# A change to a kernel

A Trainium2 kernel in raw Bass. Each change is traced through the code before it is run; then its result is given, and at the end why.

## The inputs

From the reference program:

~~~python
kernel_name = 'mk_seq_postln_d1_jaxref_r8_bf8921'
_drawn_inputs = setup_inputs
def setup_inputs(seed: int=0):
    np.random.seed(seed)
    _w = jnp.asarray
    def _L0_attn_setup():
        import jax, jax.numpy as jnp
        import numpy as np
        DIM = 128
        HEADS = 16
        DIM_HEAD = 64
        key = jax.random.key(seed)
        ks = jax.random.split(key, 6)
        inner = HEADS * DIM_HEAD
        s = lambda fan_in: 1.0 / np.sqrt(fan_in)
        return {'x': jax.random.normal(ks[0], (4, 512, DIM), dtype=jnp.float32), 'W_qkv': jax.random.normal(ks[1], (DIM, inner * 3), dtype=jnp.float32) * s(DIM), 'W_f': jax.random.normal(ks[2], (DIM_HEAD, DIM_HEAD), dtype=jnp.float32) * s(DIM_HEAD), 'b_f': jax.random.normal(ks[3], (DIM_HEAD,), dtype=jnp.float32) * 0.01, 'W_out': jax.random.normal(ks[4], (inner, DIM), dtype=jnp.float32) * s(inner), 'b_out': jax.random.normal(ks[5], (DIM,), dtype=jnp.float32) * 0.01}
    _L0_attn_in = _L0_attn_setup()
    def _L0_ffn_setup():
        import jax, jax.numpy as jnp
        import numpy as np
        NUM_EXPERTS = 8
        TOP_K = 2
        key = jax.random.key(seed)
        ks = jax.random.split(key, 6)
        B, S, D, F = (2, 256, 128, 512)
        E = NUM_EXPERTS
        sd = 1.0 / np.sqrt(D)
        sf = 1.0 / np.sqrt(F)
        return {'x': jax.random.normal(ks[0], (B, S, D), dtype=jnp.float32), 'gate_w': jax.random.normal(ks[1], (E, D), dtype=jnp.float32) * sd, 'w1': jax.random.uniform(ks[2], (F, E, D), dtype=jnp.float32, minval=-sd, maxval=sd), 'b1': jax.random.uniform(ks[3], (E, F), dtype=jnp.float32, minval=-sd, maxval=sd), 'w2': jax.random.uniform(ks[4], (D, E, F), dtype=jnp.float32, minval=-sf, maxval=sf), 'b2': jax.random.uniform(ks[5], (E, D), dtype=jnp.float32, minval=-sf, maxval=sf)}
    _L0_ffn_in = _L0_ffn_setup()
    _d = {'L0_attn_x': _L0_attn_in['x'], 'L0_attn_W_qkv': _L0_attn_in['W_qkv'], 'L0_attn_W_f': _L0_attn_in['W_f'], 'L0_attn_b_f': _L0_attn_in['b_f'], 'L0_attn_W_out': _L0_attn_in['W_out'], 'L0_attn_b_out': _L0_attn_in['b_out'], 'L0_ffn_gate_w': _L0_ffn_in['gate_w'], 'L0_ffn_w1': _L0_ffn_in['w1'], 'L0_ffn_b1': _L0_ffn_in['b1'], 'L0_ffn_w2': _L0_ffn_in['w2'], 'L0_ffn_b2': _L0_ffn_in['b2']}
    _x0 = _d['L0_attn_x']
    _d['L0_attn_x'] = jax.random.normal(jax.random.fold_in(jax.random.key(seed), 1), (8, 512, 128), dtype=_x0.dtype)
    del _x0
    return _d
def setup_inputs(seed=0):
    import zlib
    import numpy as np
    out = dict(_drawn_inputs(seed))
    spreads = {}
    factors = {'L0_attn_b_f': 8.0, 'L0_attn_b_out': 4.464, 'L0_ffn_b1': 7.025, 'L0_ffn_b2': 4.959}
    for name, (base, spread) in spreads.items():
        noise = np.random.default_rng([zlib.crc32(name.encode()), seed]).standard_normal(out[name].shape)
        drawn = base * np.exp(spread * noise) if base else spread * noise
        out[name] = jnp.asarray(drawn.astype(out[name].dtype))
    for name, factor in factors.items():
        out[name] = (out[name] * factor).astype(out[name].dtype)
    return out
~~~

## The kernel

This version passes the check below. Parts that the changes do not touch are left out, as marked.

~~~python
from contextlib import ExitStack
import numpy as np
import concourse.bass as bass
from concourse import mybir
ALU = mybir.AluOpType
ACT = mybir.ActivationFunctionType
AX_X = mybir.AxisListType.X
F32 = mybir.dt.float32
F32R = mybir.dt.float32r
BF16 = mybir.dt.bfloat16
I32 = mybir.dt.int32
U32 = mybir.dt.uint32
ds = bass.ds
P = 128
D = 128
B, S = 8, 512
N = B * S
TILES = S // P
H, DH = 16, 64
HD = H * DH
CH = HD // P
E, F = 8, 512
FC = F // P
TOPK = 2
PIECES = TILES * TOPK
BLK = 256
NBLK = (N * TOPK + E * (BLK - 1)) // BLK
REGION = N + BLK
SAFE = 6
EARLY = -(-(SAFE * S * TOPK - E * (BLK - 1)) // BLK)
LATE = NBLK - EARLY
ERAS = (4, SAFE, B - 1, B)
def whole(batches):
    return (batches * S * TOPK + E * (BLK - 1)) // BLK
NEEDS = [max(EARLY + E, whole(4)) if g < 4 else whole(6) if g < 6 else whole(g + 1) for g in range(B)]
FETCH = {30: 0, 31: 1, 33: 2, 34: 3, 37: 4, 38: 5}
STAT_AT = {30: 0, 32: 1, 34: 2, 36: 3, 38: 4, 39: 5, 40: 6}
# ... lines 38 to 44 stand in the diff
LN_EPS = 1e-5
NORM_EPS = 1e-6
RSQRT_SEED = float(0x5F3759DF)
# ... lines 48 to 55 stand in the diff
                  ("first", E), ("block", NBLK), ("step", 16), ("turn", len(ERAS) * E), ("take", 2), ("spread", HD)):
    _C[_name] = (_at, _at + _n)
    _at += _n
C_COLS = _at
QUAD = 32
def shape_constants():
    c = np.zeros((P, C_COLS), np.float32)
    def put(name, value):
        lo, hi = _C[name]
        value = np.asarray(value, np.float32).reshape(-1, hi - lo)
        c[:len(value) if len(value) > 1 else P, lo:hi] = value
    p = np.arange(P)
    put("ident", np.eye(P))
    put("tri", p[:, None] < p[None, :])
    put("ones", np.ones((P, P)))
    put("mask", (p[:, None, None] // DH + 2 * np.arange(CH)[None, :, None] == np.arange(QUAD)[None, None, :] % H))
    put("iota", np.arange(E)[None])
    put("dest", TOPK * (B * TILES * p[:, None, None] + np.arange(B * TILES)[None, :, None]) + np.arange(TOPK)[None, None, :])
    put("first", (REGION * np.arange(E))[None])
    put("block", np.arange(NBLK)[None])
    put("step", (BLK * np.arange(16))[None])
# ... lines 77 to 84 left out
def program(nc, x, xT, wqkvT, wf, bf, wout, bout, gwT, w12, consts, out):
    ctx = ExitStack()
    with ctx:
        def sb(name, shape, dt=F32):
            return ctx.enter_context(nc.sbuf_tensor(name, shape, dt))
        def pb(name, shape, dt=F32):
            return ctx.enter_context(nc.psum_tensor(name, shape, dt))
        def sem(name):
            return ctx.enter_context(nc.semaphore(name))
        wb = nc.dram_tensor("expert_weights", [E, P, W_ROW], F32, kind="Internal").ap()
        xs = nc.dram_tensor("expert_rows", [XS_ROWS, ROW], F32, kind="Internal").ap()
        ys = nc.dram_tensor("expert_results", [TOPK * N, D], F32, kind="Internal").ap()
        cst = sb("cst", [P, _C["spread"][0]])
        def con(name, rows=P):
            lo, hi = _C[name]
            return cst[0:rows, lo:hi]
        x_raw = sb("x_raw", [P, B * TILES, D])
        xT_raw = sb("xT_raw", [P, N])
# ... lines 103 to 109 stand in the diff
        k_hi, k_lo = sb("k_hi", [P, TILES, HD], F32R), sb("k_lo", [P, TILES, HD], F32R)
        q_act = sb("q_act", [P, CH, S])
        gm = sb("gm", [P, HD])
        mixed = sb("mixed", [P, CH, D])
        kT = sb("kT", [P, KT_SLOTS, S])
        ksum = sb("ksum", [P, CH])
        qn = sb("qn", [P, 4, S])
        rows_2 = [sb(f"rows{i}", [P, TILES, TOPK, ROW]) for i in range(2)]
        zeros = sb("zeros", [P, BLK // P, ROW])
        warm = sb("warm", [P, 2])
        wfd = sb("wfd", [P, P])
        bf_col = sb("bf_col", [P, 1])
        bout_col = sb("bout_col", [P, 1])
        gw = sb("gw", [P, E])
        gwc = sb("gwc", [P, E])
        ones_b = sb("ones_b", [P, P], BF16)
        tri_b = sb("tri_b", [P, P], BF16)
        ksd = sb("ksd", [P, CH, QUAD])
        rn = sb("rn", [P, 2, S])
        r_hi, r_rest = sb("r_hi", [P, S], F32R), sb("r_rest", [P, S])
# ... lines 130 to 150 left out
        upto = sb("upto", [1, 5, E])
        run = [sb(f"run{i}", [1, 16 + len(ERAS) * E]) for i in range(2)]
        run_e = [sb(f"run_e{i}", [1, 16 + 2 * E]) for i in range(2)]
        taken = sb("taken", [1, 1 + 2 * E])
        share = sb("share", [1, 2 * E])
        left = sb("left", [1, len(ERAS) * E])
        at_row = sb("at_row", [1, len(ERAS) * E])
        jump = sb("jump", [1, len(ERAS) * E])
        endi = sb("endi", [1, E], I32)
        tab = sb("tab", [1, 3, NBLK])
        tabi = sb("tabi", [1, 2, NBLK], I32)
        wqkvT_sb = q_act[:, :, :].rearrange("p c s -> p (c s)")[:, 0:3 * HD].rearrange("p (c d) -> p c d", d=D)
        q_space = q_act[:, :, :].rearrange("p c s -> p (c s)")
        spread_raw = q_space[:, 3 * HD:4 * HD].rearrange("p (c d) -> p c d", d=P)
        woutd = x1[:, 0:2 * CH, :].rearrange("p (c a) d -> p c a d", a=2)
        zT = qn[:, 3, :]
        kT_space = kT[:, :, :].rearrange("p c s -> p (c s)")
# ... lines 168 to 180 stand in the diff
                for space, i in ((x1_space, 0), (x1_space, 1), (x1_space, 2), (x1_space, 3), (qn_space, 0), (qn_space, 1), (vo, 0), (vo, 1))]
        psA = pb("psA", [P, 2, 1024])
        psG = pb("psG", [P, 2, 512])
        psO = pb("psO", [P, 512])
        psS = pb("psS", [P, 512])
        bankA = [psA[:, i // 2, i % 2 * 512:(i % 2 + 1) * 512] for i in range(4)]
        psS_l = psS[:, 0:TILES * E].rearrange("p (t e) -> p t e", e=E)
        psO_z = psO[:, :].rearrange("p (t d) -> p t d", d=D)
        psS_c = psS[:, TILES * E:(2 * TILES + 1) * E].rearrange("p (t e) -> p t e", e=E)
        psX2 = [psG[:, 0, 0:BLK], psO[:, 0:BLK]]
        psH = [psA[:, v, :].rearrange("p (c s) -> p c s", c=FC) for v in range(2)]
        psY2 = [bank[:, 0:2 * D].rearrange("p (t d) -> p t d", d=D) for bank in (psG[:, 1, :], psS)]
        def bank_of(n):
            return n % 2 if n >= PAIRED else 0
        def before(n):
            return n if n <= PAIRED else n - 1
        in_c, in_fold, in_x0, in_x, in_small = (sem(n) for n in ("in_c", "in_fold", "in_x0", "in_x", "in_small"))
        cleared, zero_ready, filled = (sem(n) for n in ("cleared", "zero_ready", "filled"))
        cast, fold_pe, fold_hi, fold_lo, mean_pe, gwc_ready = (
            sem(n) for n in ("cast", "fold_pe", "fold_hi", "fold_lo", "mean_pe", "gwc_ready"))
        xT_h, xT_l, x_h, x_l = (sem(n) for n in ("xT_h", "xT_l", "x_h", "x_l"))
        kT_pe, kT_done, kr_pe, k_h, k_l, q_pe, q_done, g_pe, g_done, m_pe, m_first, m_second = (
            sem(n) for n in ("kT_pe", "kT_done", "kr_pe", "k_h", "k_l", "q_pe", "q_done", "g_pe", "g_done", "m_pe", "m_first", "m_second"))
        ksum_done, ks_done, n_pe, n_step, qn_done, o_pe, zT_done = (
            sem(n) for n in ("ksum_done", "ks_done", "n_pe", "n_step", "qn_done", "o_pe", "zT_done"))
# ... lines 206 to 213 stand in the diff
        warmed, ends, padded, filled_rows = sem("warmed"), sem("ends"), sem("padded"), sem("filled_rows")
        scattered_2 = [sem(f"scattered_{i}") for i in range(2)]
        scattered_last, cleared_row = [sem(f"scattered{o}") for o in (B - 2, B - 1)], sem("cleared_row")
        f_in, f_out = ([sem(f"{n}{g}") for g in range(B)] for n in ("f_in", "f_out"))
        f_sum, f_stats, f_ln, f_norm, f_norm_dve = (sem(n) for n in ("f_sum", "f_stats", "f_ln", "f_norm", "f_norm_dve"))
        f_last = [sem(f"f_last{h}") for h in range(2)]
        N_STEPS, LN_STEPS, ST_STEPS, ROUTE_STEPS = 3, 12, 2 * TILES, 22
        TOP_AT, HOT_AT = 10, 13
        class Steps:
            def __init__(self, eng, which, done):
                self.eng, self.which, self.n = eng, which, done
            def __call__(self, ins):
                ins.then_inc(self.which, 1)
                self.n = self.n + 1
            def wait(self):
                self.eng.wait_ge(self.which, self.n)
        def wait_alone(eng, which, value):
            eng.wait_ge(which, value)
            eng.nop(nofuse=True)
        block = ctx.enter_context(nc.Block())
        out_v = out.rearrange("b (t p) d -> p (b t) d", p=P)
        @block.sync
        def _(sp):
            wqkv_v = wqkvT.rearrange("(c p) d -> p c d", p=P)
            sp.dma_start(wqkvT_sb[:, CH:2 * CH, :], wqkv_v[:, CH:2 * CH, :]).then_inc(in_fold, 16)
            sp.dma_start(xT_raw[:, 0:S], xT[:, 0:S]).then_inc(in_x0, 16)
            sp.dma_start(wqkvT_sb[:, 0:CH, :], wqkv_v[:, 0:CH, :]).then_inc(in_fold_q, 16)
            x_v = x.rearrange("(t p) d -> p t d", p=P)
            sp.dma_start(wqkvT_sb[:, 2 * CH:, :], wqkv_v[:, 2 * CH:, :]).then_inc(in_fold_v, 16)
            sp.wait_ge(cleared, 2)
            wout_v = wout.rearrange("(c a p) n -> a p c n", a=2, p=DH)
            for a in range(2):
                sp.dma_start(woutd[DH * a:DH * a + DH, :, a, :], wout_v[a]).then_inc(in_fold_v, 16)
            sp.dma_start(x_raw[:, 0:TILES, :], x_v[:, 0:TILES, :]).then_inc(in_xr0, 16)
            sp.dma_start(spread_raw[:, :, :], consts[:, _C["spread"][0]:C_COLS].rearrange("p (c d) -> p c d", d=P)).then_inc(in_spread, 16)
            sp.dma_start(xT_raw[:, S:N], xT[:, S:]).then_inc(in_x, 16)
# ... lines 250 to 261 stand in the diff
                    sp.wait_ge(e_y, n - W_SLOTS + 1)
                sp.dma_start(w_raw[n % W_SLOTS], wb[ds(expert, 1), :, :].rearrange("a p n -> (a p) n")).then_inc(e_w[n % W_SLOTS], 16)
            def load_rows(n):
                first = sp.value_load(tabi[0:1, 1, n:n + 1], min_val=0, max_val=NOWHERE)
                sp.dma_start(xrow[n % ROW_SLOTS], xs[ds(first, BLK), :].rearrange("(c p) d -> p c d", p=P)).then_inc(e_x[n % ROW_SLOTS], 16)
            sp.wait_ge(table, 2)
            for which in scattered_2:
                sp.wait_ge(which, 16 * TILES * TOPK * SAFE // 2)
            for n in range(W_SLOTS):
                if n == 7:
                    sp.wait_ge(e_T, 1)
                load_rows(n)
                load_weights(n)
            y_v = ys.rearrange("(p t k) d -> p t k d", p=P, k=TOPK)
            def fetch(g):
                wait_stored(NEEDS[g])
                sp.dma_start(pair[g], y_v[:, g * TILES:(g + 1) * TILES, :, :]).then_inc(f_in[g], 16)
            def clear_end(ex):
                end = sp.value_load(endi[0:1, ex:ex + 1], min_val=ex * REGION, max_val=(ex + 1) * REGION - BLK)
                sp.dma_start(xs[ds(end, BLK), :].rearrange("(p f) c -> p (f c)", p=P),
# ... lines 282 to 285 left out
            for n in range(W_SLOTS, NBLK):
                if 11 <= n < 15:
                    if n == 11:
                        sp.wait_ge(ends, 1)
                    for ex in (2 * (n - 11), 2 * (n - 11) + 1):
                        clear_end(ex)
                if n == EARLY:
# ... lines 293 to 295 left out
                    for which in scattered_last:
                        sp.wait_ge(which, 16 * TILES * TOPK)
# ... lines 298 to 304 left out
            wait_stored(NBLK)
            for h in range(2):
                at = slice((B - 1) * TILES + 2 * h, (B - 1) * TILES + 2 * h + 2)
                sp.dma_start(pair[B - 1][:, 2 * h:2 * h + 2, :, :], y_v[:, at, :, :]).then_inc(f_last[h], 16)
# ... lines 309 to 313 left out
        def _(pool):
# ... lines 315 to 327 left out
            low(xT_lo[:, :], xT_raw[:, 0:S], xT_hi[:, :]).then_inc(xT_l, 1)
            for b in range(B + 1):
# ... lines 330 to 336 left out
                if b == B - 1:
                    pool.wait_ge(g_pe, 2 * b + 1)
                    scatter(b - 2, range(TILES, PIECES))
                if b + 1 < B:
                    pool.wait_ge(xT_h, b + 2)
                    low(xT_lo[:, :], xT_raw[:, (b + 1) * S:(b + 2) * S], xT_hi[:, :]).then_inc(xT_l, 1)
            def store(n):
                pool.wait_ge(e_y, n + 1)
                u, r = n % SLOTS, n % ROW_SLOTS
                for c in range(2):
                    pool.indirect_dma_start(ys, bass.IndirectOffsetOnAxis(ap=xrow[r][:, c, D:D + 1].bitcast(I32), axis=0),
                                            yrow[u][:, c, :], None, bounds_check=TOPK * N - 1, oob_is_err=False).then_inc(e_out[r], 16)
            pool.wait_ge(e_T, 4)
            scatter(B - 2, (TILES, TILES + 1))
            for n in range(NBLK):
# ... lines 352 to 357 left out
        def _(pe):
            mm = pe.matmul
            def three(outp, a_hi, a_lo, b_hi, b_lo, start=True, stop=True):
                mm(outp, a_hi, b_hi, start=start, stop=False)
                mm(outp, a_hi, b_lo, start=False, stop=False)
                return mm(outp, a_lo, b_hi, start=False, stop=stop)
            pe.wait_ge(in_fold, 48)
            for c in range(CH):
                last = mm(psA[:, 1, c * P:(c + 1) * P], wqkvT_sb[:, CH + c, :], wfd[:, :], start=True, stop=True)
# ... lines 367 to 370 left out
            mm(psS[:, 0:E], con("ones"), gw[:, :], start=True, stop=True).then_inc(mean_pe, 1)
            pe.wait_ge(in_fold_q, 16)
            for c in range(CH):
                last = mm(psG[:, c // 4, c % 4 * P:(c % 4 + 1) * P], wqkvT_sb[:, c, :], wfd[:, :], start=True, stop=True)
            last.then_inc(fold_pe, 1)
            def fold_values():
# ... lines 377 to 379 left out
                for cc in range(CH):
                    if cc == 4:
                        pe.wait_ge(fold_lo, 3)
                    last = mm((psO, psS, psG[:, 0, :], psG[:, 1, :])[cc // 2][:, cc % 2 * 256:(cc % 2 + 1) * 256],
# ... lines 384 to 386 left out
            def logits(p):
                pe.wait_ge(zT_done, p + 1)
                pe.wait_ge(route, ROUTE_STEPS * p)
                for j in range(TILES):
                    last = mm(psS_l[:, j, :], zT[:, j * P:(j + 1) * P], gwc[:, :], start=True, stop=True)
# ... lines 392 to 395 left out
            def ranks(o):
                pe.wait_ge(route, ROUTE_STEPS * o + HOT_AT)
                mm(psS_c[:, :, :], tri_b[:, :], hot_sum[:, :, :], start=True, stop=False)
                for j in range(TILES):
                    last = mm(psS_c[:, j + 1:, :], ones_b[:, :], hot_sum[:, j:j + 1, :].broadcast_to([P, TILES - j, E]),
                              start=False, stop=j == TILES - 1)
                last.then_inc(c_pe, 1)
            def attention(b):
                cur, prev, old = b < B, 1 <= b <= B, b >= 2
                p, o = b - 1, b - 2
                def keys(c):
# ... lines 407 to 412 left out
                    at = slice(c * P, (c + 1) * P)
                    three(bankA[c % 2], wk_hi[:, at], wk_lo[:, at], xT_hi[:, :], xT_lo[:, :]).then_inc(kT_pe, 1)
                def turn_keys(c):
# ... lines 416 to 424 left out
                    for t in range(TILES):
                        at = slice(t * P, (t + 1) * P)
                        last = pe.transpose(bankA[2 + c % 2][:, at], kT[:, (CH * b + c) % KT_SLOTS, at], con("ident"))
                    last.then_inc(kr_pe, 1)
                def spread_norm(c):
# ... lines 430 to 436 left out
                    mm(psG[:, c % 2, :], spread[:, c, :], r_hl[:, :], start=True, stop=True).then_inc(bc_pe, 1)
                def output(c):
# ... lines 439 to 444 left out
                    mm(psO[:, :], mixed[:, c, :], qn[:, c % 4, :], start=c == 0, stop=c == CH - 1).then_inc(o_pe, 1)
                def queries(c):
# ... lines 447 to 452 left out
                    at = slice(c * P, (c + 1) * P)
                    three(bankA[c % 4], wq_hi[:, at], wq_lo[:, at], xT_hi[:, :], xT_lo[:, :]).then_inc(q_pe, 1)
                def norms():
# ... lines 456 to 461 left out
                    for c in range(CH):
                        at = slice(c % 4 * QUAD, (c % 4 + 1) * QUAD)
                        last = mm(psG[at, 1, :], ksd[:, c, :], q_act[:, c, :], start=c < 4, stop=c >= 4, tile_position=(0, c % 4 * QUAD))
                    last.then_inc(n_pe, 1)
                def gram(h, tiles):
# ... lines 467 to 474 left out
                    cols = slice(h * 512, (h + 1) * 512)
                    for t in tiles:
                        last = three(psG[:, h, :], x_hi[:, t, :], x_lo[:, t, :], k_hi[:, t, cols], k_lo[:, t, cols],
                                     start=t == 0, stop=t == TILES - 1)
                    if tiles[-1] == TILES - 1:
                        last.then_inc(g_pe, 1)
                def mix(half):
                    pe.wait_ge(g_done, 2 * b + half + 1)
                    for i in range(H // 2):
                        h, a = half * H // 2 + i, i % 2
                        last = mm(bankA[2 + half][a * DH:(a + 1) * DH, i // 2 * D:(i // 2 + 1) * D], gm[:, h * DH:(h + 1) * DH],
                                  vo[:, h * D:(h + 1) * D], start=True, stop=True, tile_position=(0, a * DH))
# ... lines 487 to 507 left out
                        fold_values()
                    for c in range(CH // 2):
                        queries(c)
                    if prev:
                        logits(p)
                    for c in range(CH // 2, CH):
                        queries(c)
                    gram(0, (0, 1))
                    norms()
                    gram(0, (2, 3))
                    gram(1, (0, 1, 2, 3))
                    mix(0)
                    mix(1)
            for b in range(B + 1):
                attention(b)
            def turn_rows(n):
                pe.wait_ge(e_x[n % ROW_SLOTS], 16 * (n // ROW_SLOTS) + 16)
# ... lines 525 to 533 stand in the diff
            def choose(n):
                if n == 0:
                    pe.wait_ge(w2_in, 16)
                if n in (0, EARLY):
                    pe.wait_ge(table, 2 if n == 0 else 4)
                return pe.value_load(tabi[0:1, 0, n:n + 1], min_val=0, max_val=E - 1)
# ... lines 540 to 559 stand in the diff
                if n >= 1:
                    pe.wait_ge(e_y0, before(n))
                for t in range(2):
                    for c in range(FC):
                        last = mm(psY2[bank_of(n)][:, t, :], hT[v][:, c, t * P:(t + 1) * P], w2_all[:, ds(expert * (FC * D) + c * D, D)], start=c == 0, stop=c == FC - 1)
                last.then_inc(e_down, 1)
            for n in range(NBLK + 2):
                if n < NBLK:
                    turn_rows(n)
                if 1 <= n <= NBLK:
                    first_layer(n - 1)
                if n == 1:
                    logits(B - 1)
                if n >= 2:
                    second_layer(n - 2, expert)
                if 1 <= n <= NBLK:
                    expert = choose(n - 1)
# ... lines 577 to 579 left out
        def _(act):
            def hi(out_, in_, func=ACT.Copy, **kw):
                return act.activation(out_, in_, func, **kw)
# ... lines 583 to 593 left out
            hi(xT_hi[:, :], xT_raw[:, 0:S]).then_inc(xT_h, 1)
            for i, (to, src) in enumerate(((wk_hi[:, 0:512], psA[:, 1, 0:512]), (wk_hi[:, 512:], psA[:, 1, 512:]),
                                           (wq_hi[:, :], psG[:, :, :].rearrange("p a s -> p (a s)")))):
                act.wait_ge(fold_pe, i + 1)
                hi(to, src).then_inc(fold_hi, 1)
# ... lines 599 to 601 left out
            def fill(o):
# ... lines 603 to 605 left out
                hi(rows_2[o % 2][:, :, :, 0:D], x1[:, o * TILES:(o + 1) * TILES, None, :].broadcast_to([P, TILES, TOPK, D]), scale=0.5).then_inc(filled_rows, 1)
            def first_norm(p):
                act.wait_ge(ln_step, LN_STEPS * (p + 1))
                for j in range(TILES):
                    act.activation(x1[:, p * TILES + j, :], psO_z[:, j, :], ACT.Identity,
                                   bias=ln[:, 3, j:j + 1], scale=ln[:, 1, j:j + 1]).then_inc(x1_done, 1)
            def attention(b):
                cur, prev, old = b < B, 1 <= b <= B, b >= 2
                p, o = b - 1, b - 2
                def key(c):
# ... lines 616 to 620 left out
                    hi(kT[:, n % KT_SLOTS, :], bankA[c % 2], ACT.Relu, bias=bf_col[:, 0:1]).then_inc(kT_done, 1)
                def key_hi(c):
                    act.wait_ge(kr_pe, CH * b + c + 1)
                    if c == 0:
                        act.wait_ge(g_pe, 2 * b)
                    hi(k_hi[:, :, c * P:(c + 1) * P], bankA[2 + c % 2].rearrange("p (t d) -> p t d", d=P)).then_inc(k_h, 1)
                def query(c):
# ... lines 628 to 633 left out
                    hi(q_act[:, c, :], bankA[c % 4], ACT.Relu, bias=bf_col[:, 0:1]).then_inc(q_done, 1)
                if cur:
# ... lines 636 to 638 left out
                    act.wait_ge(g_pe, 2 * b)
                    hi(x_hi[:, :, :], x_raw[:, b * TILES:(b + 1) * TILES, :]).then_inc(x_h, 1)
                for c in range(CH):
                    if cur and c + 1 < CH:
                        key(c + 1)
                    if cur:
                        key_hi(c)
                    if old and c == 3:
                        exponents(o)
                    if old and c == 6:
                        fill(o)
                if cur:
                    for c in range(CH):
                        query(c)
                if cur:
                    if prev:
                        first_norm(p)
                    if b + 1 < B:
                        if b == 0:
# ... lines 658 to 663 stand in the diff
                            act.wait_ge(m_pe, 2 * b)
                        hi(gm[:, h * 512:(h + 1) * 512], psG[:, h, :]).then_inc(g_done, 1)
                    act.wait_ge(n_step, N_STEPS * (b + 1))
                    act.wait_ge(r_l, b)
                    hi(r_hi[:, :], rn[:, 1, :]).then_inc(r_h, 1)
                    hi(r_rest[:, :], rn[:, 1, :], scale=con("take")[:, 1:2]).then_inc(r_h, 1)
                    act.wait_ge(m_pe, 2 * b + 1)
                    act.wait_ge(o_pe, CH * b)
                    hi(mixed[:, 0:CH // 2, :], bankA[2].rearrange("p (c d) -> p c d", d=D)).then_inc(m_first, 1)
            for b in range(B + 1):
                attention(b)
            act.activation(warm[:, 1:2], zeros[:, 0, 0:1], ACT.Gelu_apprx_tanh).then_inc(warmed, 1)
            def last_norm(g):
                act.wait_ge(f_ln, LN_STEPS * (1 if g < 4 else 2 if g < 6 else g - 3))
                some = TILES if g < B - 1 else 2
                for t in range(some):
                    i = g * TILES + t
                    act.activation(pair[g][:, t, 1, :], pair[g][:, t, 0, :], ACT.Identity,
                                   bias=ln[:, 3, i:i + 1], scale=ln[:, 1, i:i + 1]).then_inc(f_norm, 1)
                act.wait_ge(f_norm, TILES * g + some)
                act.dma_start(out_v[:, g * TILES:g * TILES + some, :], pair[g][:, 0:some, 1, :]).then_inc(f_out[g], 16)
            def gelu(n):
                v, u = n % 2, n % W_SLOTS
                act.wait_ge(e_w[u], 16 * (n // W_SLOTS) + 16)
                for c in range(FC):
                    act.wait_ge(e_up, FC * n + c // 2 * 2 + 2)
# ... lines 690 to 712 stand in the diff
                    first_norm(B - 1)
                    exponents(B - 1)
                if n == 4:
                    fill(B - 1)
                if n in NORM_AT:
                    last_norm(NORM_AT[n])
            for g in range(1, B):
                last_norm(g)
        @block.vector
        def _(dve):
            def lo(out_, full_, hi_):
                return dve.tensor_tensor(out_, full_, hi_.bitcast(F32), ALU.subtract)
            def norm_steps(step, cols):
                v, y, t, nb = (ln[:, i, cols] for i in range(4))
                step(dve.tensor_scalar(v, mv[:, cols, 1], LN_EPS, None, ALU.add))
                step.wait()
                step(dve.tensor_scalar(y.bitcast(I32), v.bitcast(I32), -0.5, RSQRT_SEED, ALU.mult, ALU.add))
# ... lines 730 to 740 left out
            dve.memset(zeros[:, :, D:D + 1].bitcast(I32), 65535).then_inc(zero_ready, 1)
# ... lines 742 to 751 left out
            folded = [(wk_hi[:, 0:512], wk_lo[:, 0:512], psA[:, 1, 0:512]), (wk_hi[:, 512:], wk_lo[:, 512:], psA[:, 1, 512:]),
                      (wq_hi[:, :], wq_lo[:, :], psG[:, :, :].rearrange("p a s -> p (a s)"))]
            for i, (h_, l_, src) in enumerate(folded):
                dve.wait_ge(fold_hi, i + 1)
                lo(l_, src, h_).then_inc(fold_lo, 1)
            dve.wait_ge(mean_pe, 1)
            dve.wait_ge(in_small, 64)
            dve.scalar_tensor_tensor(gwc[:, :], psS[:, 0:E], -1.0 / D, gw[:, :], ALU.mult, ALU.add).then_inc(gwc_ready, 1)
# ... lines 760 to 763 left out
            def count(lo_, n):
                tb.wait()
                tb(dve.tensor_tensor(full[:, 0:n * E, :], hist[:, lo_:lo_ + n, :].rearrange("p r e -> p (r e)")[:, :, None].broadcast_to([1, n * E, 16]),
                                     con("step", 1)[:, None, :].broadcast_to([1, n * E, 16]), ALU.is_gt))
# ... lines 768 to 776 left out
            def place_blocks(cum, n):
                eras = n // E
                tb(dve.scalar_tensor_tensor(at_row[:, 0:n].rearrange("p (a e) -> p a e", e=E), at_row[:, 0:n].rearrange("p (a e) -> p a e", e=E),
                                            float(BLK), first_[:, None, :].broadcast_to([1, eras, E]), ALU.mult, ALU.add))
# ... lines 781 to 784 left out
            def gone(cum, n, k):
                table_ = past[0][:, 0:n * k].rearrange("p (n k) -> p n k", k=k)
                tb(dve.tensor_tensor(table_, cum[:, None, 16:16 + k].broadcast_to([1, n, k]),
                                     con("block", 1)[:, 0:n, None].broadcast_to([1, n, k]), ALU.is_le))
                tb.wait()
            def summed(to, by, n, k):
                table_, scaled = (past[i][:, 0:n * k].rearrange("p (n k) -> p n k", k=k) for i in range(2))
                tb(dve.tensor_tensor(scaled, table_, by[:, None, 0:k].broadcast_to([1, n, k]), ALU.mult))
                tb.wait()
                tb(dve.tensor_reduce(tab[:, to, 0:n], scaled, AX_X, ALU.add))
                tb.wait()
            def write_table(lo_, n):
                tb(dve.scalar_tensor_tensor(tab[:, 2, 0:n], con("block", 1)[:, 0:n], float(BLK), tab[:, 1, 0:n], ALU.mult, ALU.add))
# ... lines 798 to 800 left out
            def early_table(part):
                A, cum = run_e[0], run_e[0]
                if part == 0:
                    tb.wait()
                    tb(dve.tensor_scalar(hist[:, 0, :], hist[:, 2, :], -float(BLK - 1), None, ALU.add))
# ... lines 806 to 850 left out
            class Router:
                def __init__(self, o):
                    self.o, self.step = o, Steps(dve, route, ROUTE_STEPS * o + 1)
                def pick(self):
                    step = self.step
                    wait_alone(dve, step.which, step.n)
                    for j in range(TILES):
                        step(dve.max(top[:, j, :], logit[:, j, :]))
                    wait_alone(dve, step.which, step.n)
                    for j in range(TILES):
                        step(dve.max_index(topi[:, j, :], top[:, j, :], logit[:, j, :]))
                    step(dve.tensor_tensor(topd[:, :, :], top[:, :, :], top[:, :, 0:1].broadcast_to([P, TILES, 8]), ALU.subtract))
                def mark(self):
# ... lines 864 to 867 left out
                    step(dve.tensor_tensor(hot[:, :, :, :].rearrange("p t k e -> p (t k) e"),
                                           con("iota")[:, None, :].broadcast_to([P, TILES * TOPK, E]),
                                           topf[:, :, :].rearrange("p t k -> p (t k)")[:, :, None].broadcast_to([P, TILES * TOPK, E]),
# ... lines 871 to 873 left out
                def weigh(self):
# ... lines 875 to 882 left out
                    step(dve.tensor_tensor(rows_2[o % 2][:, :, :, D + 1], tope[:, :, 0:TOPK],
                                           den[:, 1, :][:, :, None].broadcast_to([P, TILES, TOPK]), ALU.mult))
                    step(dve.tensor_copy(rows_2[o % 2][:, :, :, D].bitcast(I32),
                                         con("dest")[:, o * TILES * TOPK:(o + 1) * TILES * TOPK].rearrange("p (t k) -> p t k", k=TOPK)))
                def place(self):
                    step, o = self.step, self.o
                    dve.wait_ge(c_pe, o + 1)
                    step(dve.tensor_tensor(rank[:, :, :], psS_c[:, 0:TILES, :], base[:, None, :].broadcast_to([P, TILES, E]), ALU.add))
                    step.wait()
                    step(dve.tensor_tensor(base[:, :], base[:, :], psS_c[:, TILES, :], ALU.add))
                    step(dve.tensor_tensor(picked[:, :, :, :], hot[:, :, :, :],
                                           rank[:, :, None, :].broadcast_to([P, TILES, TOPK, E]), ALU.mult))
# ... lines 895 to 900 left out
            def means(p):
# ... lines 902 to 905 left out
                wait_alone(dve, st.which, st.n)
# ... lines 907 to 909 left out
            def scale_logits(p):
                norm_steps(Steps(dve, ln_step, LN_STEPS * p), slice(0, TILES))
                dve.wait_ge(ln_step, LN_STEPS * (p + 1))
                dve.wait_ge(l_pe, p + 1)
                dve.tensor_tensor(logit[:, :, :], psS_l, ln[:, 1, 0:TILES][:, :, None].broadcast_to([P, TILES, E]),
                                  ALU.mult).then_inc(route, 1)
            def attention(b):
# ... lines 917 to 924 left out
                def key_lo(c):
                    dve.wait_ge(k_h, CH * b + c + 1)
                    at = slice(c * P, (c + 1) * P)
                    lo(k_lo[:, :, at], bankA[2 + c % 2].rearrange("p (t d) -> p t d", d=P), k_hi[:, :, at]).then_inc(k_l, 1)
# ... lines 929 to 934 left out
                def mixed_second():
                    dve.wait_ge(m_pe, 2 * b + 2)
                    dve.wait_ge(o_pe, CH * b)
                    dve.tensor_copy(mixed[:, CH // 2:, :], bankA[3].rearrange("p (c d) -> p c d", d=D)).then_inc(m_second, 1)
# ... lines 939 to 959 left out
                if prev:
                    dve.wait_ge(o_pe, CH * b)
                    dve.scalar_tensor_tensor(zT[:, :], psO[:, :], bout_col[:, 0:1], xT_raw[:, p * S:(p + 1) * S],
# ... lines 963 to 965 left out
                if cur:
                    dve.wait_ge(ksum_done, CH // 2 * (b + 1))
                    dve.wait_ge(n_pe, b)
                    dve.tensor_tensor(ksd[:, :, :], con("mask").rearrange("p (c h) -> p c h", h=QUAD),
                                      ksum[:, :, None].broadcast_to([P, CH, QUAD]), ALU.mult).then_inc(ks_done, 1)
                if b == B - 1:
                    for part in range(3):
                        early_table(part)
                if cur and prev:
                    means(p)
                    scale_logits(p)
                if cur:
                    dve.wait_ge(n_pe, b + 1)
                    ns = Steps(dve, n_step, N_STEPS * b)
                    ns(dve.tensor_scalar(rn[:, 0, :], psG[:, 1, :], NORM_EPS, None, ALU.add))
                    ns.wait()
# ... lines 982 to 987 stand in the diff
                    dve.wait_ge(r_h, 2 * b + 2)
                    dve.scalar_tensor_tensor(r_hl[:, :], r_hi[:, :].bitcast(F32), con("take")[:, 0:1], r_rest[:, :],
                                             ALU.mult, ALU.add).then_inc(r_l, 1)
                    mixed_second()
            for b in range(B + 1):
                attention(b)
            def result(n):
                u, r = n % SLOTS, n % ROW_SLOTS
                dve.wait_ge(e_down, n + 1)
                if n >= SLOTS:
                    dve.wait_ge(e_out[(n - SLOTS) % ROW_SLOTS], 32 * ((n - SLOTS) // ROW_SLOTS + 1))
                dve.tensor_tensor(yrow[u][:, :, :], psY2[bank_of(n)], b2_bc[n % W_SLOTS], ALU.add).then_inc(e_y0, 1)
                dve.wait_ge(e_y0, n + 1)
                for c in range(2):
                    dve.scalar_tensor_tensor(yrow[u][:, c, :], yrow[u][:, c, :], xrow[r][:, c, D + 1:D + 2], xrow[r][:, c, 0:D],
                                             ALU.mult, ALU.add).then_inc((e_y1, e_y)[c], 1)
            def last_means(g, tiles, arrived):
                dve.wait_ge(arrived, 16)
                at = slice(tiles[0], tiles[-1] + 1)
                dve.tensor_tensor(pair[g][:, at, 0, :], pair[g][:, at, 0, :], pair[g][:, at, 1, :], ALU.add).then_inc(f_sum, 1)
                dve.wait_ge(f_sum, g + 1 + (tiles[0] > 0))
                st = Steps(dve, f_stats, 2 * (g * TILES + tiles[0]))
                for t in tiles:
                    st(dve.bn_stats(stats[:, g * TILES + t, :], pair[g][:, t, 0, :]))
                wait_alone(dve, st.which, st.n)
                for t in tiles:
                    st(dve.bn_aggr(mv[:, g * TILES + t, :], stats[:, g * TILES + t, :]))
# ... lines 1015 to 1032 stand in the diff
                    means(B - 1)
                    scale_logits(B - 1)
                if n == 2:
                    last_router.pick()
                if n == 3:
                    last_router.mark()
                if n == 4:
                    last_router.weigh()
                if n == 5:
                    last_router.place()
                    last_router.step.wait()
                    dve.tensor_copy(endi[:, :], base[0:1, :]).then_inc(ends, 1)
                if 6 <= n < 11:
                    late_table(n - 6)
                if n in STAT_AT:
                    last_means(STAT_AT[n], range(TILES), f_in[STAT_AT[n]])
                if n in CHAIN_AT:
# ... lines 1050 to 1059 left out
def kernel(L0_attn_x, L0_attn_W_qkv, L0_attn_W_f, L0_attn_b_f, L0_attn_W_out, L0_attn_b_out,
# ... lines 1061 to 1065 left out
    x = np.asarray(L0_attn_x).reshape(N, D)
    w1 = np.transpose(np.asarray(L0_ffn_w1), (1, 2, 0))
    b1 = np.transpose(np.asarray(L0_ffn_b1).reshape(E, FC, P), (0, 2, 1))
    w2 = np.transpose(np.asarray(L0_ffn_w2).reshape(D, E, FC, P), (1, 3, 2, 0)).reshape(E, P, FC * D)
    b2 = np.broadcast_to(np.asarray(L0_ffn_b2)[:, None, :], (E, P, D))
    arrays = {
        "x": f(x), "xT": f(x.T), "wqkvT": f(np.asarray(L0_attn_W_qkv).T), "wf": f(L0_attn_W_f), "bf": f(L0_attn_b_f),
        "wout": f(L0_attn_W_out), "bout": f(L0_attn_b_out), "gwT": f(np.asarray(L0_ffn_gate_w).T),
        "w12": f(np.concatenate([w1, b1, w2, b2], axis=2)),
# ... lines 1075 to 1078 left out
    out = nc.dram_tensor("out", (B, S, D), F32, kind="ExternalOutput").ap()
# ... lines 1080 to 1082 left out
~~~

## The check

Each version is built for the chip and then run in the instruction-level simulator with its race detector on. The run must end, and the outputs must be finite and agree with the reference within bounds. A version can fail by a data race, a semaphore race, a deadlock, NaN or inf, wrong values, a read of memory that it has not written, or a refusal by the build. The simulator fills memory that was never written with NaN and refuses most reads of bytes that still belong to an earlier tile.

## Change 1, to the kernel above

~~~diff
--- before.py
+++ after.py
@@ -38,7 +38,6 @@
 CHAIN_AT = {37: ((0, 4),), 40: ((4, 6), (6, 7))}
 NORM_AT = {38: 0}
 PAIRED = 8
-SPLIT = 11
 ROW = D + 4
 XS_ROWS = E * REGION + BLK
 NOWHERE = E * REGION
@@ -48,8 +47,9 @@
 SLOTS = 6
 ROW_SLOTS = 10
 KT_SLOTS = 4
-W_ROW = F + FC + D
-W_SLOTS = 10
+W_ROW = 2 * F + FC + D
+SPLIT_AT = {0: (0,), 1: (1,), 2: (2,), 3: (3,), 4: (4,), 5: (5, 6), 6: (7,)}
+W_SLOTS = 8
 _C = {}
 _at = 0
 for _name, _n in (("ident", P), ("tri", P), ("ones", P), ("mask", CH * 32), ("iota", E), ("dest", B * TILES * TOPK),
@@ -103,7 +103,9 @@
         x1 = sb("x1", [P, B * TILES, D])
         wq_hi, wq_lo = sb("wq_hi", [P, HD], F32R), sb("wq_lo", [P, HD], F32R)
         wk_hi, wk_lo = sb("wk_hi", [P, HD], F32R), sb("wk_lo", [P, HD], F32R)
-        w_more = sb("w_more", [P, 5 * W_ROW])
+        w_more = sb("w_more", [P, 2 * W_ROW], F32R)
+        w1_raw = [sb(f"w1_raw{i}", [P, F])[:, :] for i in range(2)]
+        w1_split = [w_more[:, 2 * F * i:2 * F * (i + 1)] for i in range(2)]
         vo = sb("vo", [P, H * D])
         xT_hi, xT_lo = sb("xT_hi", [P, S], F32R), sb("xT_lo", [P, S], F32R)
         x_hi, x_lo = sb("x_hi", [P, TILES, D], F32R), sb("x_lo", [P, TILES, D], F32R)
@@ -168,13 +170,14 @@
         rn_space = rn[:, :, :].rearrange("p a s -> p (a s)")
         qn_space = qn[:, :, :].rearrange("p a s -> p (a s)")
         past = [qn_space[0:1, a * 704:(a + 1) * 704] for a in range(2)]
-        rows_T = r_rest[:, :]
         hT = [q_space[:, v * FC * BLK:(v + 1) * FC * BLK].rearrange("p (c s) -> p c s", c=FC) for v in range(2)]
         yrow = [q_space[:, 2 * FC * BLK + 2 * u * D:2 * FC * BLK + 2 * (u + 1) * D].rearrange("p (c d) -> p c d", d=D) for u in range(SLOTS)]
         xrow = [space[:, 2 * u * ROW:2 * (u + 1) * ROW].rearrange("p (c d) -> p c d", d=ROW)
                 for space, fit in ((kT_space, 7), (rn_space, ROW_SLOTS - 7)) for u in range(fit)]
-        w_raw = [space[:, u * W_ROW:(u + 1) * W_ROW] for space in (xT_raw[:, :], w_more[:, :]) for u in range(W_SLOTS // 2)]
-        b2_bc = [w[:, None, F + FC:].broadcast_to([P, 2, D]) for w in w_raw]
+        w1_slot = [space[:, u * W_ROW:(u + 1) * W_ROW] for space, fit in (
+            (k_hi[:, :, :].rearrange("p t n -> p (t n)"), 3), (k_lo[:, :, :].rearrange("p t n -> p (t n)"), 3), (w_more[:, :], W_SLOTS - 6)) for u in range(fit)]
+        w_raw = [w.bitcast(F32) for w in w1_slot]
+        b2_bc = [w[:, None, 2 * F + FC:].broadcast_to([P, 2, D]) for w in w_raw]
         w2_all = x_raw[:, :, :].rearrange("p c d -> p (c d)")
         x1_space = x1[:, :, :].rearrange("p c d -> p (c d)")
         pair = [space[:, i * TILES * TOPK * D:(i + 1) * TILES * TOPK * D].rearrange("p (t k d) -> p t k d", k=TOPK, d=D)
@@ -206,8 +209,11 @@
         z_pe, l_pe, c_pe, st_step, ln_step, x1_done, route, exp_done, table = (
             sem(n) for n in ("z_pe", "l_pe", "c_pe", "st_step", "ln_step", "x1_done", "route", "exp_done", "table"))
         e_x, e_w, e_out = ([sem(f"{n}{u}") for u in range(ROW_SLOTS)] for n in ("e_x", "e_w", "e_out"))
-        e_T, e_Th, e_Tl, e_wh, e_wl, e_up, e_gelu, e_down, e_y0, e_y1, e_y = (
-            sem(n) for n in ("e_T", "e_Th", "e_Tl", "e_wh", "e_wl", "e_up", "e_gelu", "e_down", "e_y0", "e_y1", "e_y"))
+        e_T, e_Th, e_Tl, e_up, e_gelu, e_down, e_y0, e_y1, e_y = (
+            sem(n) for n in ("e_T", "e_Th", "e_Tl", "e_up", "e_gelu", "e_down", "e_y0", "e_y1", "e_y"))
+        in_w1 = [sem(f"in_w1_{i}") for i in range(2)]
+        w1_h, w1_l = sem("w1_h"), sem("w1_l")
+        w1_out = [sem(f"w1_out{i}") for i in range(2)]
         wb_in, w2_in = sem("wb_in"), sem("w2_in")
         in_xr0, in_fold_q, in_fold_v, tab_step = (sem(n) for n in ("in_xr0", "in_fold_q", "in_fold_v", "tab_step"))
         r_h, r_l, bc_pe, in_spread, spread_ready = (sem(n) for n in ("r_h", "r_l", "bc_pe", "in_spread", "spread_ready"))
@@ -250,12 +256,23 @@
             sp.dma_start(x_raw[:, TILES:, :], x_v[:, TILES:, :]).then_inc(in_x, 16)
             sp.wait_ge(zero_ready, 2)
             sp.dma_start(xs[NOWHERE:NOWHERE + BLK, :].rearrange("(p f) c -> p f c", p=P), zeros[:, :, :]).then_inc(filled, 16)
-            sp.dma_start(wb[:, :, 0:F + FC], w12[:, :, 0:F + FC]).then_inc(wb_in, 16)
-            sp.dma_start(wb[:, :, F + FC:], w12[:, :, F + FC + FC * D:]).then_inc(wb_in, 16)
+            def load_w1(ex):
+                sp.dma_start(w1_raw[ex % 2], w12[ex, :, 0:F]).then_inc(in_w1[ex % 2], 16)
+            sp.dma_start(wb[:, :, 2 * F:2 * F + FC], w12[:, :, F:F + FC]).then_inc(wb_in, 16)
+            sp.dma_start(wb[:, :, 2 * F + FC:], w12[:, :, F + FC + FC * D:]).then_inc(wb_in, 16)
+            load_w1(0)
+            load_w1(1)
+            for ex in range(E):
+                sp.wait_ge(w1_l, ex + 1)
+                sp.dma_start(wb[ex, :, 0:2 * F], w1_split[ex % 2].bitcast(F32)).then_inc(w1_out[ex % 2], 16)
+                if ex + 2 < E:
+                    load_w1(ex + 2)
             sp.wait_ge(x_l, B)
             sp.wait_ge(x_h, B)
             sp.dma_start(w2_all.rearrange("p (e n) -> p e n", e=E), w12[:, :, F + FC:F + FC + FC * D].rearrange("e p n -> p e n")).then_inc(w2_in, 16)
             sp.wait_ge(wb_in, 32)
+            for which in w1_out:
+                sp.wait_ge(which, 16 * E // 2)
             def load_weights(n):
                 expert = sp.value_load(tabi[0:1, 0, n:n + 1], min_val=0, max_val=E - 1)
                 if n >= W_SLOTS:
@@ -525,9 +542,7 @@
                 if n == 0:
                     pe.wait_ge(qn_done, CH * B)
                 else:
-                    pe.wait_ge(e_Th, before(n))
-                    if before(n) > SPLIT:
-                        pe.wait_ge(e_Tl, before(n) - SPLIT)
+                    pe.wait_ge(e_Tl, before(n))
                 for c in range(2):
                     last = pe.transpose(psX2[bank_of(n)][:, c * P:(c + 1) * P], xrow[n % ROW_SLOTS][:, c, 0:D], con("ident"))
                 last.then_inc(e_T, 1)
@@ -540,20 +555,14 @@
             def first_layer(n):
                 v = n % 2
                 u = n % W_SLOTS
-                pe.wait_ge(e_Th, n + 1)
+                pe.wait_ge(e_Tl, n + 1)
                 pe.wait_ge(e_w[u], 16 * (n // W_SLOTS) + 16)
                 if n >= 2:
                     pe.wait_ge(e_gelu, FC * (n - 1))
                 at = slice(v * BLK, (v + 1) * BLK)
-                if n >= SPLIT:
-                    pe.wait_ge(e_Tl, n - SPLIT + 1)
-                    pe.wait_ge(e_wl, n - SPLIT + 1)
                 for c in range(FC):
-                    if n >= SPLIT:
-                        w = slice(v * F + c * P, v * F + (c + 1) * P)
-                        three(psH[v][:, c, :], wq_hi[:, w], wq_lo[:, w], xT_hi[:, at], xT_lo[:, at]).then_inc(e_up, 1)
-                        continue
-                    mm(psH[v][:, c, :], w_raw[u][:, c * P:(c + 1) * P], rows_T[:, at], start=True, stop=True).then_inc(e_up, 1)
+                    three(psH[v][:, c, :], w1_slot[u][:, c * P:(c + 1) * P], w1_slot[u][:, F + c * P:F + (c + 1) * P],
+                          xT_hi[:, at], xT_lo[:, at]).then_inc(e_up, 1)
             def second_layer(n, expert):
                 v = n % 2
                 pe.wait_ge(e_gelu, FC * (n + 1))
@@ -658,6 +667,11 @@
                             act.wait_ge(in_x, 32)
                         act.wait_ge(q_pe, CH * (b + 1))
                         hi(xT_hi[:, :], xT_raw[:, (b + 1) * S:(b + 2) * S]).then_inc(xT_h, 1)
+                    for ex in SPLIT_AT.get(b, ()):
+                        act.wait_ge(in_w1[ex % 2], 16 * (ex // 2 + 1))
+                        if ex >= 2:
+                            act.wait_ge(w1_out[ex % 2], 16 * (ex // 2))
+                        hi(w1_split[ex % 2][:, 0:F], w1_raw[ex % 2]).then_inc(w1_h, 1)
                     for h in range(2):
                         act.wait_ge(g_pe, 2 * b + h + 1)
                         if h == 0:
@@ -690,23 +704,14 @@
                     if c == 0 and n >= 2:
                         act.wait_ge(e_down, n - 1)
                     act.activation(hT[v][:, c, :], psH[v][:, c, :], ACT.Gelu_apprx_tanh,
-                                   bias=w_raw[u][:, F + c:F + c + 1]).then_inc(e_gelu, 1)
-            def weight_hi(n):
-                v, u = n % 2, n % W_SLOTS
-                act.wait_ge(e_w[u], 16 * (n // W_SLOTS) + 16)
-                if n >= SPLIT + 2:
-                    act.wait_ge(e_up, FC * (n - 1))
-                hi(wq_hi[:, v * F:(v + 1) * F], w_raw[u][:, 0:F]).then_inc(e_wh, 1)
+                                   bias=w_raw[u][:, 2 * F + c:2 * F + c + 1]).then_inc(e_gelu, 1)
             for n in range(NBLK + 1):
                 if n < NBLK:
                     act.wait_ge(e_T, n + 1)
                     if n >= 2:
                         act.wait_ge(e_up, FC * (n - 1))
                     v = n % 2
-                    to = rows_T if n < SPLIT else xT_hi
-                    hi(to[:, v * BLK:(v + 1) * BLK], psX2[bank_of(n)], scale=2.0).then_inc(e_Th, 1)
-                if SPLIT <= n + 1 < NBLK:
-                    weight_hi(n + 1)
+                    hi(xT_hi[:, v * BLK:(v + 1) * BLK], psX2[bank_of(n)], scale=2.0).then_inc(e_Th, 1)
                 if n >= 1:
                     gelu(n - 1)
                 if n == 3:
@@ -982,6 +987,9 @@
                     for h in range(2):
                         half = slice(h * S // 2, (h + 1) * S // 2)
                         ns(dve.reciprocal(rn[:, 1, half], rn[:, 0, half]))
+                    for ex in SPLIT_AT.get(b, ()):
+                        dve.wait_ge(w1_h, ex + 1)
+                        lo(w1_split[ex % 2][:, F:], w1_raw[ex % 2], w1_split[ex % 2][:, 0:F]).then_inc(w1_l, 1)
                     if b == B - 1:
                         early_table(3)
                         early_table(4)
@@ -1015,18 +1023,12 @@
                 st.wait()
             def last_chain(lo_, hi_):
                 norm_steps(Steps(dve, f_ln, LN_STEPS * (0 if lo_ < 4 else 1 if lo_ < 6 else lo_ - 4)), slice(lo_ * TILES, hi_ * TILES))
-            def weight_lo(n):
-                v, u = n % 2, n % SLOTS
-                dve.wait_ge(e_wh, n - SPLIT + 1)
-                lo(wq_lo[:, v * F:(v + 1) * F], w_raw[n % W_SLOTS][:, 0:F], wq_hi[:, v * F:(v + 1) * F]).then_inc(e_wl, 1)
             last_router = Router(B - 1)
             for n in range(NBLK + 2):
-                if SPLIT <= n < NBLK:
+                if n < NBLK:
                     at = slice(n % 2 * BLK, (n % 2 + 1) * BLK)
                     dve.wait_ge(e_Th, n + 1)
                     dve.scalar_tensor_tensor(xT_lo[:, at], psX2[bank_of(n)], 2.0, xT_hi[:, at].bitcast(F32), ALU.mult, ALU.subtract).then_inc(e_Tl, 1)
-                if SPLIT <= n + 1 < NBLK:
-                    weight_lo(n + 1)
                 if n >= 2:
                     result(n - 2)
                 if n == 1:
~~~

### Trace

1. Hunks in order.
   - `SPLIT` goes. `W_ROW` goes from 644 to 1156, `W_SLOTS` from 10 to 8, and `SPLIT_AT` is new.
   - `w_more` becomes `[P, 2*W_ROW]` F32R. New: `w1_raw` (2 × 512) and `w1_split` (views of `w_more`).
   - `rows_T` goes. `w1_slot`/`w_raw` move from `xT_raw` and `w_more` to `k_hi` (3), `k_lo` (3) and `w_more` (2). `b2_bc` is shifted.
   - `e_wh`, `e_wl` go; `in_w1`, `w1_h`, `w1_l`, `w1_out` come.
   - SP stages w1 through `w1_raw` and writes split halves into `wb`.
   - PE waits `e_Tl` in place of `e_Th`/`SPLIT`, and always uses `three`.
   - ACT does the high half in attention; bias offset becomes `2*F`; `weight_hi` goes.
   - DVE does the low half in attention; `weight_lo` goes; the `xT_lo` subtraction runs for every n.

2. Sizes. `k_hi` holds 4·1024 = 4096 columns and three slots take 3468. `w_more` has 2312 columns, two slots. `w1_split` reaches column 2048 of those 2312. A row is 1024 of w1, 4 of b1, 128 of b2, and `b2_bc` from 1028 has 128 columns. SBUF change: −3220 + 2312 + 1024 = +116 words, 464 bytes per partition. The growth is small and the total cannot be formed from the print.

3. Does the staging loop close? `load_w1(0)` and `load_w1(1)` raise `in_w1[0]` and `in_w1[1]` to 16. ACT at b=0 takes ex=0, waits 16, writes the high half, `w1_h`=1. DVE waits 1, writes the low half, `w1_l`=1. SP then stores `w1_split[0]` and issues `load_w1(2)`; both readers of `w1_raw[0]` are finished by then, since `w1_l` follows `w1_h`. For ex=2 at b=2: `in_w1[0]`>=32 and `w1_out[0]`>=16, which is the store of ex=0. b=5 has ex 5 and 6: ex=6 needs `in_w1[0]`>=64, from `load_w1(6)` issued after `w1_l`=5 in batch 4. Last trip, ex=7 at b=6: `in_w1[1]`>=64 needs `w1_l`=6, given in batch 5. Each semaphore has one DMA in flight per value waited for. No cycle.

4. Is `wb` complete before it is loaded? SP waits `wb_in` 32 and each `w1_out` for 64, which is four stores of 16. The same waits protect slots 6 and 7, which lie on `w_more`: the stores have finished reading before `load_weights(6)` writes.

5. PE, ACT and DVE in the expert loop. `turn_rows(1)` waits `e_Tl`>=1, given at the head of DVE's n=0, which needs `e_Th`=1, which needs `e_T`=1. `turn_rows(9)` waits 8 and uses bank 1 while block 8 is in bank 0. Each psX2 read by DVE follows ACT's read through `e_Th`, so those two do not collide in a bank. Rewriting `xT_lo` for n=12 is ordered after `first_layer(10)`: ACT waits `e_up` 4·11 before `e_Th` 13. DVE's subtraction comes first in each trip, ahead of `result(n - 2)` and the router, so PE's next transpose depends on none of them. No hang appears here.

6. Weight slot reuse: for n=8, `sp.wait_ge(e_y, 1)`; block 0 has used its w1, its bias and its b2 by then. Rows 8 and 9 now load in the second loop; its row wait is partly left out. They follow the `e_T` wait at n=7 on SP, which covers `rn`.

7. New first writes to old buffers: slots 0 to 5 are now DMA destinations over `k_hi` and `k_lo`. Who reads those last? PE in `gram` of batch 7:
   `three(psG[:, h, :], x_hi[:, t, :], x_lo[:, t, :], k_hi[:, t, cols], k_lo[:, t, cols], ...)`.
   Order on PE: `gram(0, (0, 1))`, `norms()`, `gram(0, (2, 3))`, `gram(1, (0, 1, 2, 3))`. `g_pe` reaches 15 after gram 0 and 16 after gram 1. The DMA of `load_weights(0)` therefore needs something that implies `g_pe`>=16.

8. Waits of SP before `load_weights(0)` (the early `cleared` and `zero_ready` aside), each examined for that implication:
   - `x_l`, `x_h` at 8: the casts of x, which precede the grams.
   - `w1_l`, `w1_out`, `wb_in`: batch 6 at the latest, or weights only.
   - `table`>=2: DVE runs `early_table(3)` and `early_table(4)` in b=7 after `dve.wait_ge(n_pe, b + 1)`. `n_pe` 8 comes from `norms()`, which PE issues before `gram(0, (2, 3))`. DVE's next printed wait tied to later PE work, `m_pe` 16 in `mixed_second`, stands after the table. The body of `early_table` is partly left out; it builds the table and no printed line ties it to gram 1.
   - `scattered_2` at 16·8·3 = 384: the last piece is batch 5's second half, issued by Pool at b=7 after `pool.wait_ge(g_pe, 2 * b + 1)`, that is 15. That covers gram 0 only.
   - `e_T`>=1 would cover everything, as `turn_rows(0)` follows all attention on PE. SP asks for it only at `n == 7`, after slots 0 to 6 have been loaded.

9. Do the bytes overlap? Slot 0 is `k_hi` columns 0 to 1155: all of tile 0, and tile 1 columns 0 to 131. Gram 1 reads tile 0 columns 512 to 1023. Slot 1 (1156 to 2311) covers tile 1's upper half, slot 2 tile 2's. Slots 3 to 5 do the same in `k_lo`. So six loads overwrite operands of twelve matmuls that no semaphore puts before them. DMA and TensorE have no order of their own: the Trainium skill's overview says engines synchronise only through semaphores.

10. Did the removed placement need such a wait? Slots 0 to 4 lay in `xT_raw` columns 0 to 3219. The latest reader there is DVE's `zT` for p=6 in b=7, which precedes `early_table(3)` on the same engine, so `table` plausibly covered it. The other five lay in `w_more` alone. Moving to `k_hi`/`k_lo` brings in PE as the last reader, and the diff adds no `g_pe` wait on SP.

11. Remaining: legality of `three` on `w1_slot` slices. They are F32R views of F32R tensors, loaded as F32 bits already split by ACT and DVE, and the DMA goes F32 to F32, so it does not cast. Arithmetic would be at least as exact as before.

12. Weighing. Staging, slot reuse and the `e_Tl` chain hold. The fault is step 8: `load_weights(0..5)` write `k_hi`/`k_lo` with at most `g_pe`>=15 behind them, while gram 1 of batch 7 still has to read them. Scatter latency may hide the overlap in time, but nothing orders the accesses, and a race detector should report that ahead of any wrong value. The forecast is a data race in SBUF between SP's weight loads and PE's last gram.

Verdict before the run: it fails with a data race (chance of passing: 13 in 100).

### Result

The version failed with a data race.

~~~text
RaceCondition: Single-core race (core 0)
WRITE(k_hi) without proper synchronization with prior op READ(k_hi) which is PE instruction #1222, but this WRITE is only synchronized with PE instructions through #1219. The current op is SDMA packets on HWDGE queue of SP (qSPDynamicHW) engines 0,1,2,3,4,5,6,7,8,9,10,11,12,13,14,15 (#30 on engine 0).
Prior Instruction I-3699 :  PE Matmult out=[dt.float32@psG_set+512:[[1024, 128], [1, 512]]] in=[dt.float32r@k_hi_set+512:[[4096, 128], [1, 512]], dt.float32r@x_lo_set:[[512, 128], [1, 128]]] start_tensor_calc=False stop_tensor_calc=False tile_size=(128, 128) tile_position=(0, 0) 
Current Instruction I-127 :  SP DMACopy out=[dt.float32@k_hi_set:[[4096, 128], [1, 1156]], R64[SP_bcreg0_lo:SP_bcreg0_hi]] in=[dt.float32@expert_weights_set:R[SP_tmp_125][[1156, 128], [1, 1156]], R64[SP_bcreg0_lo:SP_bcreg0_hi]] queue=qSPDynamicHW mode=Copy oob_is_err=True cce_op=AluOpType.bypass single_packet=False ant_dge_precooked=True  update:S[e_w0]+=16
~~~

## Trying a fix

Steps 7 to 9 found this. `k_hi_set+512` with `psG_set+512` is `gram(1, ...)`, tile 0. Reader #1222 ends its first `three`, so #1219 fits the last matmul of `gram(0, (2, 3))`, `g_pe` 15. SP needs `g_pe` 16 before any slot load, `k_lo` included.

~~~diff
--- before.py
+++ after.py
@@ -283,4 +283,5 @@
                 sp.dma_start(xrow[n % ROW_SLOTS], xs[ds(first, BLK), :].rearrange("(c p) d -> p c d", p=P)).then_inc(e_x[n % ROW_SLOTS], 16)
             sp.wait_ge(table, 2)
+            sp.wait_ge(g_pe, 2 * B)
             for which in scattered_2:
                 sp.wait_ge(which, 16 * TILES * TOPK * SAFE // 2)
~~~

`g_pe` reaches 16 on the last matmul of batch 7's `gram(1, (0, 1, 2, 3))`, so all reads of `k_hi` and `k_lo` end before slots 0 to 5 are written. Nothing in attention printed above waits for these SP loads, so no deadlock is expected, and no space or increment is added. Slots 6 and 7 stay covered by `w1_out`. The risk is a second fault the first one hid, in the expert loop or a left-out line. Chance of passing: 84 in 100.

The patched version passed the check.

The run confirms that the wait orders SP's loads behind gram 1 and that no second fault showed in the simulator; the patched version was not run on a chip. The patch cures the fault. "before any slot load" is too wide: slots 6 and 7 lie on `w_more`, covered by `w1_out`. The wait also stands before `load_rows(0)`, which writes `kT` and not the operands of gram 1.

## Why change 1 failed

The deciding rule is on the architecture page of the Trainium skill: engines synchronise only through semaphores, and unsynchronised access to one memory is a real hazard. Before the change the same load code wrote `xT_raw` and `w_more`, so PE's gram operands were never its destination. A chip could therefore feed weights into the last gram; not run.

The trace in hindsight. Step 8 decided it: it found that only `g_pe` 15 stands behind the first loads and that `e_T` is asked for too late. Step 7 supplied the reader.

Step 9 is false in "operands of twelve matmuls". Three slots end at column 3467, while tile 3's upper half starts at 3584, so its three matmuls are untouched and nine are hit.

The message settles the doubt over the left-out body of `early_table`: nothing there orders SP behind #1222. Steps 8 and 10 rested partly on left-out lines, step 10 with "plausibly".

Two smaller slips did not move the verdict. In step 8, DVE's next printed wait tied to later PE work is not `m_pe` 16 but `r_h` 16, which ACT gives only after its own wait for `g_pe` 16; it too stands after the table. In step 11, "at least as exact as before" is unsupported for blocks 0 to 10, where one F32 matmul gave way to three that leave out the low-by-low product.

To carry over. When DMA destinations move onto a buffer with earlier uses, list the last accesses of those bytes and check that the waits before the DMA imply that each has completed, through its own increment or one ordered after it. An increment that comes before the access is not enough.
